# A change to a kernel

A Trainium2 kernel in raw Bass. Each change is traced through the code before it is run; then its result is given, and at the end why.

## The inputs

From the reference program:

~~~python
kernel_name = 'mk_decoder_preln_d2_seqx_r4_00baa5'
~~~

The reference program's inputs, by name, type and shape:

~~~text
x: float32 [2, 1024, 256]
ctx_768: float32 [2, 154, 192]
L0_attn_w_q: float32 [16, 16]
L0_attn_b_q: float32 [16, 16]
L0_attn_phi_q: float32 [16, 16]
L0_attn_w_k: float32 [16, 16]
L0_attn_b_k: float32 [16, 16]
L0_attn_phi_k: float32 [16, 16]
L0_attn_w_v: float32 [16, 16]
L0_attn_b_v: float32 [16, 16]
L0_attn_w_out: float32 [256]
L0_attn_b_out: float32 [256]
L0_xattn_ln1_g: float32 [256]
L0_xattn_ln1_b: float32 [256]
L0_xattn_ln2_g: float32 [192]
L0_xattn_ln2_b: float32 [192]
L0_xattn_Wq: float32 [256, 256]
L0_xattn_bq: float32 [256]
L0_xattn_Wk: float32 [192, 256]
L0_xattn_bk: float32 [256]
L0_xattn_Wv: float32 [192, 256]
L0_xattn_bv: float32 [256]
L0_xattn_Wo: float32 [256, 256]
L0_xattn_bo: float32 [256]
L0_ffn_gate_weight: float32 [8, 256]
L0_ffn_e_score_correction_bias: float32 [8]
L0_ffn_gate_proj: float32 [8, 128, 256]
L0_ffn_up_proj: float32 [8, 128, 256]
L0_ffn_down_proj: float32 [8, 256, 128]
L1_attn_q_w: float32 [256, 256]
L1_attn_q_b: float32 [256]
L1_attn_k_w: float32 [256, 256]
L1_attn_k_b: float32 [256]
L1_attn_v_w: float32 [256, 512]
L1_attn_v_b: float32 [512]
L1_attn_g_w: float32 [256, 512]
L1_attn_g_b: float32 [512]
L1_attn_o_w: float32 [512, 256]
L1_attn_o_b: float32 [256]
L1_xattn_Wq: float32 [256, 512]
L1_xattn_Wk: float32 [192, 512]
L1_xattn_Wv: float32 [192, 512]
L1_xattn_Wo: float32 [512, 256]
L1_xattn_bo: float32 [256]
L1_ffn_k0: bool [512, 1024]
L1_ffn_k1: bool [1024, 1024]
L1_ffn_k2: bool [1024, 256]
L1_ffn_s0: float32 []
L1_ffn_s1: float32 []
L1_ffn_s2: float32 []
~~~

## The kernel

This version passes the check below. Parts that the changes do not touch are left out, as marked.

~~~python
from contextlib import ExitStack
import math
import numpy as np
import concourse.bass as bass
from concourse import mybir
from concourse.alu_op_type import AluOpType as ALU
ACT = mybir.ActivationFunctionType
F32 = mybir.dt.float32
F16 = mybir.dt.float16
BF16 = mybir.dt.bfloat16
U8 = mybir.dt.uint8
AX_X = mybir.AxisListType.X
P = 128
B, S, D = 2, 1024, 256
NT = B * S // P
TB = S // P
H0, DH = 16, 16
EPS = 1e-5
TABLE = 1024
STEP = 2.0 * math.pi / TABLE
CURVE = STEP * STEP / 2.0
CURVE_OFF = (1.0 - CURVE / 4.0) / CURVE
ROUND1 = 1.5 * 2.0 ** 23
ROUND_TURN = ROUND1 * TABLE
MASKED = -1e15
P_BIAS = 7 * math.log(2.0)
V_SCALE = 2.0 ** -10
SIN_SCALE = float(np.nextafter(np.float32(STEP), np.float32(0)))
class Signals:
    def __init__(self, nc):
        self.nc, self.all = nc, []
    def new(self, name):
        self.all.append(self.nc.alloc_semaphore(name))
# ... lines 34 to 39 left out
class Tally:
    def __init__(self, eng, sem):
        self.eng, self.sem, self.base, self.seen = eng, sem, 0, 0
    def mark(self, ins):
        ins.then_inc(self.sem, 1)
        self.seen += 1
    def link(self, ins):
        self.mark(ins)
        self.eng.wait_ge(self.sem, self.base + self.seen)
    def enter(self, i, per):
        self.before = self.base + self.seen
        self.base, self.seen, self.per = self.before + i * per, 0, per
    def leave(self, n):
        assert self.seen == self.per, (self.seen, self.per)
        self.base, self.seen = self.before + n * self.per, 0
def wait(eng, sem, n):
    if not (isinstance(n, int) and n <= 0):
        eng.wait_ge(sem, n)
# ... lines 58 to 63 stand in the diff
        signals = ctx.enter_context(Signals(nc))
        sem = lambda n: signals.new(f"t_{n}")
        ps = lambda n, s, d=F32: ctx.enter_context(nc.psum_tensor(f"t_{n}", s, d))
        ident = sb("ident", [P, P])
        xn = sb("xn", [P, NT, H0, 2, DH])
        trow = sb("trow", [P, S])
        angle = sb("angle", [P, 2, 2 * S])
        frac = sb("frac", [P, 2, 2 * S])
        tmp = sb("tmp", [P, 2 * S])
        qk = sb("qk", [P, 2, 2, S])
        v1 = sb("v1", [P, B, H0, TB, DH + 1])
        pT = sb("pT", [P, RING, 512])
        oT = sb("oT", [P, 2, 512])
        ou = sb("ou", [P, 2, 512])
        of = sb("of", [P, 2, 512])
        st = sb("st", [P, NT, 6])
        sm = sb("sm", [P, 6, NT])
        params = sb("params", [6, D])
        twice = sb("twice", [6, H0, 2, DH])
        cols = sb("cols", [P, 4, 6])
        recs = sb("recs", [P, 4, 2])
        rows = sb("rows", [P, 4, D])
# ... lines 86 to 135 stand in the diff
            own.link(g.memset(ident[:], 0.0))
            g.affine_select(out=ident[:], in_=ident[:], compare_op=ALU.not_equal, fill=1.0, base=0,
                            pattern=[[-1, P]], channel_multiplier=1).then_inc(s_const, 1)
            g.memset(sm[:, 5, :], -0.5).then_inc(s_const, 1)
# ... lines 140 to 162 stand in the diff
            L = own.link
            v.memset(ot[0][:], 0.0).then_inc(ot_cleared, 1)
# ... lines 165 to 174 stand in the diff
                me, mo, qe, qo = (st[:, tiles, k] for k in (1, 4, 2, 5))
                s0, s1, s2, s3 = (sm[:, k, tiles] for k in range(4))
                L(v.tensor_tensor(s0, me, mo, ALU.subtract))
                L(v.tensor_tensor(s0, s0, s0, ALU.mult))
                L(v.tensor_tensor(s1, qe, qo, ALU.add))
                L(v.tensor_scalar(s0, s0, 0.25, EPS, ALU.mult, ALU.add))
# ... lines 181 to 186 stand in the diff
                                    ALU.subtract, ALU.mult).then_inc(xn_ready, 1)
            def gains(dst, w):
                L(v.scalar_tensor_tensor(dst, w, -1.0, w, ALU.mult, ALU.max))
                L(v.tensor_scalar(dst, dst, 1.0, None, ALU.add))
                L(v.reciprocal(dst, dst))
            def reduce_turns(a, f, t_, offset):
                L(v.tensor_scalar(a, a, TABLE / (2 * math.pi), offset, ALU.mult, ALU.add))
                L(v.tensor_scalar(t_, a, ROUND_TURN, ROUND_TURN, ALU.add, ALU.subtract))
# ... lines 195 to 229 stand in the diff
                sums = ot[j][:].rearrange("p (t h d) -> p t h d", t=4, h=4)
                dst = ou[:, g % 2, 256 * j:256 * j + 256].rearrange("p (t h d) -> p t h d", t=4, h=4)
                if 2 * g + j:
                    v.wait_ge(ot_free, 2 * g + j)
                L(v.reciprocal(rec[:], sums[:, :, :, DH]))
                v.tensor_tensor(dst, sums[:, :, :, 0:DH], rec[:].unsqueeze(3).broadcast_to((P, 4, 4, DH)), ALU.mult).then_inc(ot_free, 1)
            def pre_o(g):
                c = slice(64 * (g % 4), 64 * (g % 4) + 64)
                a, f = ou[:, g % 2, :], of[:, g % 2, :]
                a3 = a.rearrange("p (t d) -> p t d", d=64)
                v.wait_ge(ot_free, 2 * g + 2)
                L(v.tensor_tensor(a3, a3, rrow[:, 1, c].unsqueeze(1).broadcast_to((P, TB, 64)), ALU.mult))
                L(v.tensor_tensor(a3, a3, rows[:, 3, c].unsqueeze(1).broadcast_to((P, TB, 64)), ALU.add))
                reduce_turns(a, f, tmp[:, 0:512], TABLE / 8.0).then_inc(o_pre, 1)
            def post_o(g):
# ... lines 245 to 304 stand in the diff
                    a.wait_ge(weighed, free)
# ... lines 306 to 329 stand in the diff
                        turn_step(1)
# ... lines 331 to 347 stand in the diff
        def _(t):
            t.wait_ge(s_const, 5)
# ... lines 350 to 376 stand in the diff
                        pieces = PIECES[slot % SLOTS]
                        if part < len(pieces):
                            j, i, at, w = pieces[part]
                            r = slice(32 * h, 32 * h + 32)
                            q0 = 512 * j + 512 - w
                            last = t.matmul(sc[n % 2][:, 512 * k + at:512 * k + at + w], qk[r, g % 2, 1, P * i:P * i + P],
                                            qk[r, g % 2, 0, q0:q0 + w], start=(part == 0), stop=True, skip_group_check=True)
                last.then_inc(filled, 1)
            def weigh(slot):
                g, s = slot // SLOTS, slot % SLOTS
                b, c = g // 4, g % 4
# ... lines 388 to 394 stand in the diff
                    begins = (s, j) in ((0, 0), (2, 1))
                    if begins and g:
                        t.wait_ge(ot_free, 2 * (g - 1) + j + 1)
                    if begins and not g:
                        t.wait_ge(ot_cleared, 2)
                    for h in range(4):
                        last = t.matmul(ot[j][32 * h:32 * h + DH + 1, 512 - w:512], v1[:, b, 4 * c + h, i, :],
                                        pT[:, (4 * slot + h) % RING, at:at + w], start=begins, stop=(s == LAST_SLOT[j]), skip_group_check=True)
                last.then_inc(weighed, 1)
            def turn_o(g, j):
                t.wait_ge(ot_copied, 2 * g + j + 1)
# ... lines 406 to 430 stand in the diff
WGAIN = 64.0
XSCALE = 16.0
def at(i):
    return bass.ds(i, 1)
def cross_attention(nc, x, ins, L):
    NH = 1 if L == 0 else 8
    E = 256 if L == 0 else 512
    HD = E // NH
    EC = E // P
    SCALE = HD ** -0.5
    RW = P if NH == 1 else 32
    PW = P + RW
    G = 1 if NH == 1 else NH // 4
    BANKS = [(0, 1)] if NH == 1 else [(0, 3), (3, 6), (6, 8)]
    NB = len(BANKS)
    pre = f"L{L}_xattn_"
    with ExitStack() as ctx:
        sb = lambda n, s, d=F32: ctx.enter_context(nc.sbuf_tensor(f"c{L}_{n}", s, d))
        signals = ctx.enter_context(Signals(nc))
        sem = lambda n: signals.new(f"c{L}_{n}")
        ps = lambda n, s, d=F32: ctx.enter_context(nc.psum_tensor(f"c{L}_{n}", s, d))
        cT = sb("cT", [P, 2, B * CTX])
        cd = sb("cd", [P, 2, B * CTX])
        cs = sb("cs", [P, B * CTX])
# ... lines 455 to 457 left out
        kT, vT = sb("kT", [P, EC, B * CTX]), sb("vT", [P, EC, B * CTX])
        c16 = sb("c16", [P, 2, 2, B * CTX], F16)
        wk16, wv16 = sb("wk16", [P, 2, 2, E], F16), sb("wv16", [P, 2, 2, E], F16)
        wqT16, wo16 = sb("wqT16", [P, 2, EC, D], F16), sb("wo16", [P, 2, EC, D], F16)
        k16, v16 = sb("k16", [P, 2, EC, B * CTX], F16), sb("v16", [P, 2, EC, B * CTX], F16)
        vz = sb("vz", [P, 2, EC, B, P], F16)
        bias = sb("bias", [P, 4, EC])
# ... lines 465 to 468 left out
        half = sb("half", [P, B * CTX])
        minus = sb("minus", [P, 1])
        epsc = sb("epsc", [P, 1])
        row = sb("row", [1, 2, D + B * CTX])
        row16 = sb("row16", [1, 2, D + B * CTX], F16)
        A = sb("A", [P, 2, 2, B, NH * CTX], F16)
        VO = sb("VO", [P, 2, B, NH + G, D], F16)
# ... lines 476 to 478 left out
        xn = sb("xn", [P, 2, D])
# ... lines 480 to 486 left out
        NTP = 2 * (NH + G)
        pT = sb("pT", [P, 2, NTP, P], F16)
# ... lines 489 to 503 left out
        stats_ready, rs_ready, xn_ready = sem("stats_ready"), sem("rs_ready"), sem("xn_ready")
# ... lines 505 to 514 left out
        steps += [("VO", (b, h)) for b in range(B) for h in range(NH)]
        steps += [("VR", (b, g)) for b in range(B) for g in range(G)]
        def bank(i):
            return ([pso[:]] + [pss[:, k, :] for k in range(NB)] + [extra[:, k, :] for k in range(3 - NB)])[i % 4]
        PARTED = [i for i, (kind, _) in enumerate(steps) if kind in ("k", "v", "A", "VO", "VR")]
        VSTEP = steps.index(("v", 0))
        FULL = [i for i, (kind, _) in enumerate(steps) if kind in ("k", "v")]
        INPUTS = [(t_[0:r, c], p_[0:r, :, c], gain) for t_, p_, gain in ((cT, c16, 1.0), (wk, wk16, WGAIN), (wv, wv16, WGAIN))
                  for c, r in ((0, P), (1, CK - P))]
        INPUTS += [(wqT[:], wqT16[:], WGAIN), (wo[:], wo16[:], WGAIN)]
        def folded(kind, c):
            if kind == "A":
                h, dc = c
                gain = aff[:, dc, 0:1] if L == 0 else XSCALE / WGAIN
                two = lambda src: src[:, 0:B * CTX].rearrange("p (b k) -> p b k", b=B)
# ... lines 530 to 552 left out
        def _(sp):
            def halves(dst, src, sem):
                sp.dma_start(dst[:, 0, :], src[0:P]).then_inc(sem, 16)
                sp.dma_start(dst[0:CK - P, 1, :], src[P:CK]).then_inc(sem, 16)
            halves(cT, ins["ctxT"], s_ctx)
            halves(wk, ins[pre + "Wk"], s_wk)
            if L == 0:
                col = lambda nm: ins[pre + nm].rearrange("(c p) -> p c", p=P)
                for j, nm in enumerate(("bk", "bv", "bq")):
                    sp.dma_start(bias[:, j, :], col(nm), allow_slow_non_contiguous=True).then_inc(s_wk, 16)
                for j, nm in enumerate(("ln1_g", "ln1_b")):
                    sp.dma_start(aff[:, :, j], col(nm), allow_slow_non_contiguous=True).then_inc(s_wk, 16)
                for j, nm in enumerate(("ln2_g", "ln2_b")):
                    v_ = ins[pre + nm]
                    sp.dma_start(aff[:, 0, 2 + j:3 + j], v_[0:P].unsqueeze(1), allow_slow_non_contiguous=True).then_inc(s_wk, 16)
                    sp.dma_start(aff[0:CK - P, 1, 2 + j:3 + j], v_[P:CK].unsqueeze(1), allow_slow_non_contiguous=True).then_inc(s_wk, 16)
            halves(wv, ins[pre + "Wv"], s_wv)
            sp.dma_start(row[:, 0, 0:D], ins[pre + "bo"].unsqueeze(0)).then_inc(s_wo, 16)
            sp.dma_start(wqT[:], ins[pre + "WqT"].rearrange("(c p) d -> p c d", p=P)).then_inc(s_wo, 16)
            sp.dma_start(wo[:], ins[pre + "Wo"].rearrange("(c p) d -> p c d", p=P)).then_inc(s_wo, 16)
            if L == 0:
                sp.dma_start(wq[:], ins[pre + "Wq"].rearrange("(c p) d -> p c d", p=P)).then_inc(s_wo, 16)
        CTX_IN, WK_IN, WV_IN, WO_IN = 2 * 16, (2 if L else 11) * 16, 2 * 16, (3 if L else 4) * 16
        @block.gpsimd
        def _(g):
# ... lines 578 to 580 left out
            g.affine_select(out=id16[:], in_=id16[:], compare_op=ALU.not_equal, fill=1.0, base=0,
                            pattern=[[-1, P]], channel_multiplier=1).then_inc(s_c, 1)
# ... lines 583 to 625 left out
        def _(v):
# ... lines 627 to 629 left out
            if L == 0:
# ... lines 631 to 638 left out
                v.tensor_scalar(cs[:], bank(1)[:, 0:B * CTX], 1.0 / CK, EPS, ALU.mult, ALU.add).then_inc(spread, 1)
# ... lines 640 to 651 left out
            for n, (src, parts, gain) in enumerate(INPUTS):
                v.wait_ge(in_high, n + 1)
                v.scalar_tensor_tensor(parts[:, 1], src, gain, parts[:, 0], ALU.mult, ALU.subtract).then_inc(in_split, 1)
            def low_of(i):
                kind, c = steps[i]
# ... lines 657 to 659 left out
                v.tensor_tensor(parts[:, 1, c, :], full[:, c, :], parts[:, 0, c, :], ALU.subtract).then_inc(prod_used, 1)
            for i, (kind, c) in enumerate(steps):
# ... lines 662 to 664 left out
                if i in PARTED and kind not in "kv":
                    v.wait_ge(high_set, PARTED.index(i) + 1)
                    (hi, lo), of, gain = folded(kind, c)
                    v.scalar_tensor_tensor(lo, of(src), gain, hi, ALU.mult, ALU.subtract).then_inc(prod_used, 1)
                    continue
                v.wait_ge(prod, i + 1)
                if kind in "kv":
                    dst, parts = (kT, k16) if kind == "k" else (vT, v16)
                    add_ = bias[:, 0 if kind == "k" else 1, c:c + 1] if L == 0 else 0.0
                    v.tensor_scalar(dst[:, c, :], src[:, 0:B * CTX], 1.0 / WGAIN, add_, ALU.mult, ALU.add).then_inc(full_set, 1)
# ... lines 675 to 687 left out
            v.scalar_tensor_tensor(row16[:, 1, 0:D], row[:, 0, 0:D], XSCALE, row16[:, 0, 0:D], ALU.mult, ALU.subtract).then_inc(bo_ready, 1)
            def xrow(t):
                return x[:, at(t), :].rearrange("p a d -> p (a d)")
            def stats(t, q, fence):
                if inside(t):
                    own.mark(v.bn_stats(st[:, q, :], xrow(t)))
                    if fence:
                        v.wait_ge(s_v, own.base + own.seen)
# ... lines 696 to 699 left out
            def normalise(t, q):
                if inside(t):
                    v.wait_ge(rs_ready, t + 1)
                    wait(v, xt_turned, t - 1)
                    link(v.tensor_scalar(xn[:, q, :], xrow(t), mv[:, q, 0:1], rs[:, q, 2:3], ALU.subtract, ALU.mult))
                    link(v.tensor_copy(xh[:, q, 0, :], xn[:, q, :]))
                    v.tensor_tensor(xh[:, q, 1, :], xn[:, q, :], xh[:, q, 0, :], ALU.subtract).then_inc(xn_ready, 1)
# ... lines 707 to 712 left out
            def weights(t, q):
                if inside(t):
                    v.wait_ge(exp_done, NB * (t + 1))
                    link(v.reciprocal(tot[:, q, 1, :], tot[:, q, 0, :]))
                    v.tensor_tensor(pt[:, q], pt[:, q], tot[:, q, 1, :].unsqueeze(2).broadcast_to((P, NH, CTX)), ALU.mult).then_inc(w_full, 1)
            def weights_low(t, q):
                if inside(t):
# ... lines 720 to 722 left out
                    v.tensor_tensor(last[1], pt[:, q, :, P:CTX], first[1], ALU.subtract).then_inc(p_ready, 1)
# ... lines 724 to 746 left out
        def _(a):
            def exps(t, q):
                if inside(t):
                    for k, (h0, h1) in enumerate(BANKS):
                        a.wait_ge(max_ready, NB * t + k + 1)
                        wait(a, p_ready, t - 1)
                        for h in range(h0, h1):
                            last = a.activation(pt[:, q, h, :], pss[:, k, (h - h0) * CTX:(h - h0 + 1) * CTX], ACT.Exp,
                                                bias=mx[:, q, 1, h:h + 1], scale=SCALE / XSCALE, accum_out=tot[:, q, 0, h:h + 1])
                        last.then_inc(exp_done, 1)
            def copy_p(t, q):
                if inside(t):
                    wait(a, out_ready, t - 1)
                    done = 0
                    for k, ts in enumerate(TURNS):
                        a.wait_ge(p_turned, TBK * t + k + 1)
                        a.copy(pT[:, q, done:done + len(ts), :].rearrange("p a b -> p (a b)"), pst[:, k, 0:len(ts) * P]).then_inc(pt_ready, 1)
# ... lines 764 to 779 left out
            if L == 0:
                a.wait_ge(spread, 1)
                a.activation(half[:], cs[:], ACT.Sqrt).then_inc(scaled, 1)
            if L == 0:
                a.wait_ge(c_normed, 1)
            for n, (src, parts, gain) in enumerate(INPUTS):
# ... lines 786 to 790 left out
                a.mul(parts[:, 0], src, gain).then_inc(in_high, 1)
            for i in PARTED:
                kind, c = steps[i]
# ... lines 794 to 797 left out
                else:
                    a.wait_ge(prod, i + 1)
                    (hi, _), of, gain = folded(kind, c)
                    a.activation(hi, of(bank(i)), ACT.Copy, scale=gain).then_inc(high_set, 1)
            loop(a, body)
        @block.tensor
        def _(t_):
# ... lines 805 to 812 left out
            for i, (kind, c) in enumerate(steps):
# ... lines 814 to 828 left out
                elif kind in "kv":
                    w = wk16 if kind == "k" else wv16
                    if c == 0:
                        t_.wait_ge(in_split, 4 if kind == "k" else 6)
# ... lines 833 to 841 left out
                elif kind == "A":
                    h, dc = c
                    rows = [(slice(0, P), ec) for ec in range(EC)] if L == 0 else [(slice(64 * (h % 2), 64 * (h % 2) + 64), h // 2)]
                    last = parted(d[:, 0:B * CTX], [(wqT16[r, :, ec, P * dc:P * dc + P], k16[r, :, ec, :]) for r, ec in rows])
                elif kind == "VO":
                    b, h = c
                    rows = [(slice(0, P), ec) for ec in range(EC)] if L == 0 else [(slice(64 * (h % 2), 64 * (h % 2) + 64), h // 2)]
# ... lines 849 to 855 left out
            def turn_x(t, q):
                if inside(t):
                    t_.wait_ge(xn_ready, t + 1)
# ... lines 859 to 915 left out
NE = 8
WSCALE = 64.0
NBLK, BT = 4, 512
class Norm:
    def __init__(self, nc, ctx, signals, x, name, psx=None):
        sb = lambda n, s, d=F32: ctx.enter_context(nc.sbuf_tensor(f"{name}_{n}", s, d))
        sem = lambda n: signals.new(f"{name}_{n}")
        self.x = x
        self.st, self.sm = sb("st", [P, NT, 6]), sb("sm", [P, 5, NT])
        self.xn, self.xh = sb("xn", [P, 2, D]), sb("xh", [P, 2, 2, D], F16)
# ... lines 926 to 929 left out
        self.stat_done, self.xn_ready, self.turned, self.ready = sem("stat_done"), sem("xn_ready"), sem("turned"), sem("ready")
    def pool(self, g, own):
        own.link(g.memset(self.id16[:], 0.0))
        g.affine_select(out=self.id16[:], in_=self.id16[:], compare_op=ALU.not_equal, fill=1.0, base=0,
                        pattern=[[-1, P]], channel_multiplier=1).then_inc(self.made, 1)
# ... lines 935 to 937 left out
    def stats(self, v, own):
        x, st, sm, L = self.x, self.st, self.sm, own.link
        flat = lambda a: a.rearrange("p a d -> p (a d)")
# ... lines 941 to 997 left out
def experts(nc, x, ins):
    with ExitStack() as ctx:
        sb = lambda n, s, d=F32: ctx.enter_context(nc.sbuf_tensor(f"m_{n}", s, d))
        signals = ctx.enter_context(Signals(nc))
        sem = lambda n: signals.new(f"m_{n}")
        ps = lambda n, s, d=F32: ctx.enter_context(nc.psum_tensor(f"m_{n}", s, d))
# ... lines 1004 to 1008 left out
        bias = sb("bias", [P, NE])
# ... lines 1010 to 1014 left out
        after = sb("after", [P, NE, NE])
# ... lines 1016 to 1038 left out
        def _(g):
# ... lines 1040 to 1043 left out
            g.affine_select(out=after[:], in_=after[:], compare_op=ALU.is_gt, fill=0.0, base=0,
                            pattern=[[-1, NE], [1, NE]], channel_multiplier=0).then_inc(s_c, 1)
            own.link(g.affine_select(out=pick[:], in_=pick[:], compare_op=ALU.not_equal, fill=1.0 / WSCALE, base=0,
                                     pattern=[[-1, NE], [0, P]], channel_multiplier=1))
            g.affine_select(out=pick[:], in_=pick[:], compare_op=ALU.not_equal, fill=1.0 / WSCALE, base=-NE,
                            pattern=[[-1, NE], [0, P]], channel_multiplier=1).then_inc(s_c, 1)
# ... lines 1050 to 1054 left out
        def _(v):
# ... lines 1056 to 1095 left out
            def add(b):
                v.wait_ge(down, (b + 1) * NE)
                for j in range(4):
                    row = x[:, bass.ds(b * 4 + j, 1), :].rearrange("p a d -> p (a d)")
                    ins_ = v.scalar_tensor_tensor(row, acc[:, j, :], 1.0 / WSCALE, row, ALU.mult, ALU.add)
# ... lines 1101 to 1206 left out
HR, KD, VD = 16, 16, 32
# ... lines 1208 to 1211 left out
def tables():
    f = np.float32
    half = (f(1.0) / np.power(f(10000.0), np.linspace(0.0, 1.0, KD // 2, dtype=f))).astype(f)
    angle = np.repeat(half, 2)
    idx = np.arange(S, dtype=f)
    turn = (idx[:, None] * angle[None, :]).astype(f).astype(np.float64)
# ... lines 1218 to 1231 left out
class Rows:
    def __init__(self, nc, ctx, signals, x, name):
        sb = lambda n, s, d=F32: ctx.enter_context(nc.sbuf_tensor(f"{name}_{n}", s, d))
        sem = lambda n: signals.new(f"{name}_{n}")
        self.x = x
        self.st, self.sm = sb("st", [P, NT, 6]), sb("sm", [P, 5, NT])
        self.xn = sb("xn", [P, 2, D])
        self.xT = sb("xT", [P, 4, B * S], F16)
        self.ident = sb("ident", [P, P])
# ... lines 1241 to 1243 left out
    def pool(self, g, own):
        own.link(g.memset(self.ident[:], 0.0))
        g.affine_select(out=self.ident[:], in_=self.ident[:], compare_op=ALU.not_equal, fill=1.0, base=0,
                        pattern=[[-1, P]], channel_multiplier=1).then_inc(self.made, 1)
# ... lines 1248 to 1251 left out
        x, st, sm, L = self.x, self.st, self.sm, own.link
# ... lines 1253 to 1268 left out
    def turn(self, t_, t, ps):
# ... lines 1270 to 1280 left out
def retention(nc, x, ins):
    with ExitStack() as ctx:
        sb = lambda n, s, d=F32: ctx.enter_context(nc.sbuf_tensor(f"r_{n}", s, d))
        signals = ctx.enter_context(Signals(nc))
        sem = lambda n: signals.new(f"r_{n}")
        ps = lambda n, s, d=F32: ctx.enter_context(nc.psum_tensor(f"r_{n}", s, d))
# ... lines 1287 to 1291 left out
        rows = Rows(nc, ctx, signals, x, "rn")
# ... lines 1293 to 1316 left out
        tiny, tiny2 = sb("tiny", [P, 1]), sb("tiny2", [1, 1])
# ... lines 1318 to 1329 left out
        STEPS = range(-4, NT + 3)
# ... lines 1331 to 1358 left out
            def mask(t, j):
                if inside(t):
                    g.wait_ge(lo_done, 2 * t + j + 1)
                    for part in range(2):
                        blk = att[:, t % 2, part, 2 * j:2 * j + 2].rearrange("p h g m -> p (h g) m")
                        last = g.affine_select(out=blk, in_=blk, compare_op=ALU.is_ge, fill=0.0, base=0,
                                               pattern=[[0, 8], [1, P]], channel_multiplier=-1)
                    last.then_inc(masked, 1)
# ... lines 1367 to 1581 left out
            def weigh(t):
                if inside(t):
                    q = t % 2
                    t_.wait_ge(masked, 2 * t + 2)
                    t_.wait_ge(vlo_done, t + 1)
                    if t % TB:
                        t_.wait_ge(u_done, t)
                    wait(t_, sq_done, t)
                    wait(t_, cen_done, t)
                    for g in range(4):
                        bank, c0 = g // 2, 4 * VC * (g % 2)
                        if t % TB:
                            mm(pso[:, bank, c0:c0 + 4 * VC], qkT[:, q, 0, g, :], u[:, q, g].rearrange("p h d -> p (h d)"),
                               start=(g % 2 == 0), stop=False, skip_group_check=True)
                        for h in range(4):
                            for pa, pv in ((0, 0), (0, 1), (1, 0)):
                                last = mm(pso[:, bank, c0 + VC * h:c0 + VC * h + VC], att[:, q, pa, h, g, :], v16[:, q, pv, 4 * g + h, :],
                                          start=(t % TB == 0 and g % 2 == 0 and h + pa + pv == 0), stop=(pa == 1), skip_group_check=True)
                    last.then_inc(pv_done, 1)
# ... lines 1601 to 1694 left out
def signed_ffn(nc, x, ins):
    with ExitStack() as ctx:
        sb = lambda n, s, d=F32: ctx.enter_context(nc.sbuf_tensor(f"f_{n}", s, d))
        signals = ctx.enter_context(Signals(nc))
        sem = lambda n: signals.new(f"f_{n}")
        ps = lambda n, s, d=F32: ctx.enter_context(nc.psum_tensor(f"f_{n}", s, d))
# ... lines 1701 to 1841 left out
    flat = lambda n, *axes: np.ascontiguousarray(a[n].transpose(*axes))
# ... lines 1843 to 1860 left out
def kernel(**inputs):
# ... lines 1862 to 1865 left out
    ins = {n: nc.dram_tensor("in_" + n, v.shape, mybir.dt.from_np(v.dtype), kind="ExternalInput").ap() for n, v in arrays.items()}
# ... lines 1867 to 1870 left out
~~~

## The check

Each version is built for the chip and then run in the instruction-level simulator with its race detector on. The run must end, and the outputs must be finite and agree with the reference within bounds. A version can fail by a data race, a semaphore race, a deadlock, NaN or inf, wrong values, a read of memory that it has not written, or a refusal by the build. The simulator fills memory that was never written with NaN and refuses most reads of bytes that still belong to an earlier tile.

## Change 1, to the kernel above

~~~diff
--- before.py
+++ after.py
@@ -58,6 +58,9 @@
 QUADS, SLOTS, EXPS = 8, 9, 12
 RING = 24
 ROOT2 = math.sqrt(2.0)
+QUADS, SLOTS, EXPS = 8, 9, 12
+RING = 24
+ROOT2 = math.sqrt(2.0)
 def table_attention(nc, x, ins):
     with ExitStack() as ctx:
         sb = lambda n, s, d=F32: ctx.enter_context(nc.sbuf_tensor(f"t_{n}", s, d))
@@ -86,50 +89,52 @@
         rrow = sb("rrow", [P, 2, D])
         rec = sb("rec", [P, 4, 4])
         shift = sb("shift", [P, 1])
-        half = sb("half", [P, 1])
+        tiny = sb("tiny", [P, 1])
         sc = [ps(f"sc{i}", [P, 1536]) for i in range(2)]
         ot = [ps(f"ot{j}", [P, 512]) for j in range(2)]
-        s_x, s_par, s_const = sem("s_x"), sem("s_par"), sem("s_const")
+        s_x, s_par, s_row, s_const = sem("s_x"), sem("s_par"), sem("s_row"), sem("s_const")
+        s_x0 = [sem("s_x00"), sem("s_x01")]
         s_v, s_g = sem("s_v"), sem("s_g")
         var_ready, rs_ready, xn_ready = sem("var_ready"), sem("rs_ready"), sem("xn_ready")
-        par_twice, par_turned, recs_ready, ot_cleared = sem("par_twice"), sem("par_turned"), sem("recs_ready"), sem("ot_cleared")
+        par_twice, par_turned, recs_ready, gains_ready, ot_cleared = sem("par_twice"), sem("par_turned"), sem("recs_ready"), sem("gains_ready"), sem("ot_cleared")
         filled, stepped, masked, weighed = sem("filled"), sem("stepped"), sem("masked"), sem("weighed")
-        qk_pre, qk_waves, qk_ready = sem("qk_pre"), sem("qk_waves"), sem("qk_ready")
-        v_pre, v_waves, v_ready = sem("v_pre"), sem("v_waves"), sem("v_ready")
-        o_pre, o_waves, x1_ready = sem("o_pre"), sem("o_waves"), sem("x1_ready")
+        qk_pre, qk_waves, qk_bent, qk_ready = sem("qk_pre"), sem("qk_waves"), sem("qk_bent"), sem("qk_ready")
+        v_pre, v_waves, v_bent, v_ready = sem("v_pre"), sem("v_waves"), sem("v_bent"), sem("v_ready")
+        o_pre, o_waves, o_bent, x1_ready = sem("o_pre"), sem("o_waves"), sem("o_bent"), sem("x1_ready")
+        v_scaled = sem("v_scaled")
         ot_copied, ot_turned, ot_free = sem("ot_copied"), sem("ot_turned"), sem("ot_free")
         PIECES = [[(0, 0, 0, 512)], [(0, 1, 0, 384), (0, 3, 384, 128)], [(0, 2, 0, 256), (1, 6, 256, 256)],
                   [(1, 0, 0, 512)], [(1, 1, 0, 512)], [(1, 2, 0, 512)], [(1, 3, 0, 512)],
                   [(1, 4, 0, 512)], [(1, 5, 0, 384), (1, 7, 384, 128)]]
         DIAGONAL = {0: (0,), 1: (0, 384), 2: (0, 256), 7: (0,), 8: (0, 384)}
         LAST_SLOT = (2, 8)
-        STEPS = [("turn", 0)]
+        STEPS = [("turn", 0, 0), ("turn", 0, 1)]
         for g in range(QUADS):
             for e in range(EXPS):
                 if g == 0 and e == 2:
-                    STEPS.append(("turn", 1))
+                    STEPS.append(("turn", 1, None))
                 if e == 11 and g + 2 < QUADS:
-                    STEPS.append(("turn", g + 2))
-                STEPS.append(("exp", EXPS * g + e))
+                    STEPS.append(("turn", g + 2, None))
+                STEPS.append(("exp", EXPS * g + e, None))
         AT = {step: n for n, step in enumerate(STEPS)}
         def exps_for(slot):
             return (4 * slot + 3) // 3
+        def pieces_of(g, h=1):
+            return 1 + h if g == 0 else g + 2
         def masks_before(slot):
             return 5 * (slot // SLOTS) + sum(s in DIAGONAL for s in range(slot % SLOTS))
         block = ctx.enter_context(nc.Block())
         @block.sync
         def _(sp):
-            for b in range(B):
-                for h in range(2):
-                    t0 = TB * b + 4 * h
-                    sp.dma_start(x[:, t0:t0 + 4, :], ins["x"][b, 512 * h:512 * h + 512].rearrange("(t p) d -> p t d", p=P)).then_inc(s_x, 16)
-                if b == 0:
-                    for j, n in enumerate(("w_q", "b_q", "phi_q", "w_k", "b_k", "phi_k")):
-                        sp.dma_start(params[j:j + 1, :], ins["L0_attn_" + n].rearrange("h d -> (h d)").unsqueeze(0)).then_inc(s_par, 16)
+            for j, n in enumerate(("w_q", "b_q", "phi_q", "w_k", "b_k", "phi_k")):
+                sp.dma_start(params[j:j + 1, :], ins["L0_attn_" + n].rearrange("h d -> (h d)").unsqueeze(0)).then_inc(s_par, 16)
             for j, n in enumerate(("w_v", "b_v")):
-                sp.dma_start(rows[:, j, :], ins["L0_attn_" + n].rearrange("h d -> (h d)").partition_broadcast(P)).then_inc(s_par, 16)
+                sp.dma_start(rows[:, j, :], ins["L0_attn_" + n].rearrange("h d -> (h d)").partition_broadcast(P)).then_inc(s_row, 16)
             for j, n in enumerate(("w_out", "b_out")):
-                sp.dma_start(rows[:, 2 + j, :], ins["L0_attn_" + n].partition_broadcast(P)).then_inc(s_par, 16)
+                sp.dma_start(rows[:, 2 + j, :], ins["L0_attn_" + n].partition_broadcast(P)).then_inc(s_row, 16)
+            for h in range(2):
+                t0 = TB + 4 * h
+                sp.dma_start(x[:, t0:t0 + 4, :], ins["x"][1, 512 * h:512 * h + 512].rearrange("(t p) d -> p t d", p=P)).then_inc(s_x, 16)
         @block.gpsimd
         def _(g):
             own = Tally(g, s_g)
@@ -140,23 +145,54 @@
             own.link(g.memset(shift[:], 0.0))
             for h in range(4):
                 own.link(g.memset(shift[32 * h:32 * h + 16, :], TABLE / 4.0))
-            g.memset(half[:], 0.5).then_inc(s_const, 1)
+            g.memset(tiny[:], 0.0).then_inc(s_const, 1)
             g.iota(trow[:], [[1, S]], base=0, channel_multiplier=0,
                    allow_small_or_imprecise_dtypes=True).then_inc(s_const, 1)
             g.memset(v1[:, :, :, :, DH:DH + 1], 1.0 / (CURVE * ROOT2)).then_inc(s_const, 1)
             g.wait_ge(s_const, 5)
-            for b in range(B):
+            def inverse_root(b):
                 g.wait_ge(var_ready, b + 1)
                 g.tensor_tensor(sm[:, 4, TB * b:TB * b + TB], sm[:, 3, TB * b:TB * b + TB], sm[:, 5, 0:TB], ALU.pow).then_inc(rs_ready, 1)
-            for slot in range(QUADS * SLOTS):
-                if slot % SLOTS in DIAGONAL:
-                    at = 4 * slot % RING
-                    g.wait_ge(stepped, AT[("exp", exps_for(slot))] + 1)
-                    for c in DIAGONAL[slot % SLOTS]:
-                        blk = pT[:, at:at + 4, c:c + P]
-                        last = g.affine_select(out=blk, in_=blk, compare_op=ALU.is_ge, fill=0.0, base=0,
-                                               pattern=[[0, 4], [1, P]], channel_multiplier=-1)
-                    last.then_inc(masked, 1)
+            def mask(slot):
+                at = 4 * slot % RING
+                g.wait_ge(stepped, AT[("exp", exps_for(slot), None)] + 1)
+                for c in DIAGONAL[slot % SLOTS]:
+                    blk = pT[:, at:at + 4, c:c + P]
+                    last = g.affine_select(out=blk, in_=blk, compare_op=ALU.is_ge, fill=0.0, base=0,
+                                           pattern=[[0, 4], [1, P]], channel_multiplier=-1)
+                last.then_inc(masked, 1)
+            def bend(f, pre, n, done):
+                g.wait_ge(pre, n)
+                g.scalar_tensor_tensor(f, f, 1.0, f, ALU.add, ALU.mult).then_inc(done, 1)
+            def scale_v():
+                a = angle[:, 1, :].rearrange("p (t h d) -> p t h d", t=TB, d=DH)
+                a3 = angle[:, 1, :].rearrange("p (t d) -> p t d", d=D)
+                gain = rrow[:, 0, :].rearrange("p (h d) -> p h d", d=DH).unsqueeze(1).broadcast_to((P, TB, H0, DH))
+                g.wait_ge(gains_ready, 1)
+                g.wait_ge(xn_ready, TB)
+                own.link(g.tensor_tensor(a, xn[:, 0:TB, :, 0, :], gain, ALU.mult))
+                g.tensor_tensor(a3, a3, rows[:, 1, :].unsqueeze(1).broadcast_to((P, TB, D)), ALU.add).then_inc(v_scaled, 1)
+            inverse_root(0)
+            halves = lambda a: a.rearrange("p (k s) -> p k s", k=2)
+            for h in range(2):
+                bend(halves(frac[:, 0, :])[:, :, 512 * h:512 * h + 512], qk_pre, h + 1, qk_bent)
+                if h == 0:
+                    scale_v()
+            bend(frac[:, 1, :], v_pre, 1, v_bent)
+            inverse_root(1)
+            for q in range(QUADS):
+                for s in (0, 1, 2):
+                    mask(SLOTS * q + s)
+                if q >= 2:
+                    bend(of[:, q % 2, :], o_pre, q - 1, o_bent)
+                if q + 1 < QUADS:
+                    bend(frac[:, (q + 1) % 2, :], qk_pre, pieces_of(q + 1), qk_bent)
+                if q == 3:
+                    bend(frac[:, 1, :], v_pre, 2, v_bent)
+                for s in (7, 8):
+                    mask(SLOTS * q + s)
+            for q in (QUADS - 2, QUADS - 1):
+                bend(of[:, q % 2, :], o_pre, q + 1, o_bent)
         @block.vector
         def _(v):
             own = Tally(v, s_v)
@@ -165,10 +201,10 @@
             v.memset(ot[1][:], 0.0).then_inc(ot_cleared, 1)
             def both(row):
                 return row.rearrange("p (h d) -> p h d", d=DH).unsqueeze(2).broadcast_to((row.shape[0], H0, 2, DH))
-            def normalise(b):
+            def statistics(b):
                 tiles = slice(TB * b, TB * b + TB)
                 for h in range(2):
-                    v.wait_ge(s_x, 16 * (2 * b + h + 1))
+                    v.wait_ge(s_x if b else s_x0[h], 32 if b else 16)
                     for t in range(TB * b + 4 * h, TB * b + 4 * h + 4):
                         own.mark(v.bn_stats(st[:, t, :], x[:, t, :]))
                 v.wait_ge(s_v, own.seen)
@@ -181,6 +217,7 @@
                 v.scalar_tensor_tensor(s3, s1, 1.0 / D, s0, ALU.mult, ALU.add).then_inc(var_ready, 1)
                 L(v.tensor_tensor(s2, me, mo, ALU.add))
                 L(v.tensor_scalar(s2, s2, 0.5, None, ALU.mult))
+            def normalise(b):
                 v.wait_ge(rs_ready, b + 1)
                 for t in range(TB * b, TB * b + TB):
                     v.tensor_scalar(xn[:, t], both(x[:, t, :]), sm[:, 2, t:t + 1], sm[:, 4, t:t + 1],
@@ -195,35 +232,44 @@
                 L(v.tensor_tensor(a, a, t_, ALU.subtract))
                 L(v.tensor_scalar(t_, a, 0.5, ROUND1, ALU.subtract, ALU.add))
                 return v.scalar_tensor_tensor(f, t_, ROUND1, a, ALU.subtract, ALU.subtract)
-            def pre_qk(g):
-                a, f = angle[:, g % 2, :], frac[:, g % 2, :]
-                v.wait_ge(stepped, AT[("turn", g)] + 1)
+            def piece(a, h):
+                return a if h is None else a.rearrange("p (k s) -> p k s", k=2)[:, :, 512 * h:512 * h + 512]
+            def pre_qk(g, h=None):
+                a, f, t_ = (piece(b, h) for b in (angle[:, g % 2, :], frac[:, g % 2, :], tmp[:]))
+                lo, hi = (0, S) if h is None else (512 * h, 512 * h + 512)
+                v.wait_ge(stepped, AT[("turn", g, h)] + 1)
                 for k in range(2):
-                    ak = a[:, S * k:S * k + S]
-                    own.mark(v.scalar_tensor_tensor(ak, trow[:], cols[:, g % 4, 3 * k + 2:3 * k + 3], ak, ALU.mult, ALU.add))
+                    ak = angle[:, g % 2, S * k + lo:S * k + hi]
+                    own.mark(v.scalar_tensor_tensor(ak, trow[:, lo:hi], cols[:, g % 4, 3 * k + 2:3 * k + 3], ak, ALU.mult, ALU.add))
                 v.wait_ge(s_v, own.seen)
-                reduce_turns(a, f, tmp[:], shift[:]).then_inc(qk_pre, 1)
-            def post_qk(g):
-                v.wait_ge(qk_waves, g + 1)
+                reduce_turns(a, f, t_, shift[:]).then_inc(qk_pre, 1)
+            def post_qk(g, h=None):
+                n = pieces_of(g, h)
+                v.wait_ge(qk_waves, n)
+                v.wait_ge(qk_bent, n)
                 if g >= 2:
-                    v.wait_ge(filled, AT[("exp", EXPS * (g - 1) - 1)] + 1)
-                v.scalar_tensor_tensor(qk[:, g % 2].rearrange("p a s -> p (a s)"), frac[:, g % 2, :], CURVE_OFF, angle[:, g % 2, :],
-                                       ALU.add, ALU.mult).then_inc(qk_ready, 1)
+                    v.wait_ge(filled, AT[("exp", EXPS * (g - 1) - 1, None)] + 1)
+                v.scalar_tensor_tensor(piece(qk[:, g % 2].rearrange("p a s -> p (a s)"), h), piece(frac[:, g % 2, :], h), CURVE_OFF + 0.25,
+                                       piece(angle[:, g % 2, :], h), ALU.add, ALU.mult).then_inc(qk_ready, 1)
             def pre_v(b):
                 a, f = angle[:, 1, :], frac[:, 1, :]
                 a3 = a.rearrange("p (t d) -> p t d", d=D)
                 a4 = a.rearrange("p (t h d) -> p t h d", t=TB, d=DH)
                 gain = rrow[:, 0, :].rearrange("p (h d) -> p h d", d=DH).unsqueeze(1).broadcast_to((P, TB, H0, DH))
-                v.wait_ge(xn_ready, TB * b + TB)
-                L(v.tensor_tensor(a4, xn[:, TB * b:TB * b + TB, :, 0, :], gain, ALU.mult))
-                L(v.tensor_tensor(a3, a3, rows[:, 1, :].unsqueeze(1).broadcast_to((P, TB, D)), ALU.add))
+                if b == 0:
+                    v.wait_ge(v_scaled, 1)
+                else:
+                    v.wait_ge(xn_ready, TB * b + TB)
+                    L(v.tensor_tensor(a4, xn[:, TB * b:TB * b + TB, :, 0, :], gain, ALU.mult))
+                    L(v.tensor_tensor(a3, a3, rows[:, 1, :].unsqueeze(1).broadcast_to((P, TB, D)), ALU.add))
                 reduce_turns(a, f, tmp[:], TABLE / 8.0).then_inc(v_pre, 1)
             def post_v(b):
                 v.wait_ge(v_waves, b + 1)
+                v.wait_ge(v_bent, b + 1)
                 dst = v1[:, b, :, :, 0:DH]
                 for t in range(TB):
                     tile_ = lambda a: a[:, D * t:D * t + D].rearrange("p (h d) -> p h d", d=DH)
-                    ins_ = v.scalar_tensor_tensor(dst[:, :, t, :], tile_(frac[:, 1, :]), CURVE_OFF, tile_(angle[:, 1, :]), ALU.add, ALU.mult)
+                    ins_ = v.scalar_tensor_tensor(dst[:, :, t, :], tile_(frac[:, 1, :]), CURVE_OFF + 0.25, tile_(angle[:, 1, :]), ALU.add, ALU.mult)
                 ins_.then_inc(v_ready, 1)
             def front_o(g, j):
                 v.wait_ge(ot_turned, 2 * g + j + 1)
@@ -245,60 +291,70 @@
                 b, c = g // 4, 64 * (g % 4)
                 a = ou[:, g % 2, :]
                 v.wait_ge(o_waves, g + 1)
-                L(v.scalar_tensor_tensor(a, of[:, g % 2, :], CURVE_OFF, a, ALU.add, ALU.mult))
+                v.wait_ge(o_bent, g + 1)
+                L(v.scalar_tensor_tensor(a, of[:, g % 2, :], CURVE_OFF + 0.25, a, ALU.add, ALU.mult))
                 xs = x[:, TB * b:TB * b + TB, c:c + 64]
                 v.scalar_tensor_tensor(xs, a.rearrange("p (t d) -> p t d", d=64), CURVE * ROOT2, xs, ALU.mult, ALU.add).then_inc(x1_ready, 1)
+            statistics(0)
             v.wait_ge(s_const, 5)
-            v.wait_ge(s_par, 16 * 10)
+            v.wait_ge(s_par, 16 * 6)
             v.tensor_copy(twice[:], both(params[:])).then_inc(par_twice, 1)
             normalise(0)
             v.wait_ge(par_turned, 1)
-            L(v.tensor_copy(cols[:].rearrange("p a b -> p (a b)"), sc[1][:, 0:24]))
+            L(v.tensor_copy(cols[:].rearrange("p a b -> p (a b)"), sc[0][:, 1024:1048]))
             for k in range(2):
                 gains(recs[:, :, k], cols[:, :, 3 * k])
             v.tensor_copy(rec[:, 0, 0:1], recs[:, 0, 0:1]).then_inc(recs_ready, 1)
+            v.wait_ge(s_row, 16 * 4)
             gains(rrow[:, 0, :], rows[:, 0, :])
-            pre_qk(0)
+            v.tensor_copy(rec[:, 0, 1:2], rrow[:, 0, 0:1]).then_inc(gains_ready, 1)
+            pre_qk(0, 0)
+            pre_qk(0, 1)
+            post_qk(0, 0)
+            post_qk(0, 1)
             pre_v(0)
-            post_qk(0)
+            gains(rrow[:, 1, :], rows[:, 2, :])
+            statistics(1)
             post_v(0)
+            pre_qk(1)
+            post_qk(1)
             normalise(1)
-            gains(rrow[:, 1, :], rows[:, 2, :])
-            pre_qk(1)
-            for g in range(QUADS + 1):
-                if g:
-                    front_o(g - 1, 1)
-                    pre_o(g - 1)
+            for g in range(1, QUADS + 1):
+                front_o(g - 1, 0)
+                if g + 1 < QUADS:
+                    pre_qk(g + 1)
+                if g == 3:
+                    pre_v(1)
+                front_o(g - 1, 1)
+                pre_o(g - 1)
                 if g + 1 < QUADS:
                     post_qk(g + 1)
                 if g == 3:
                     post_v(1)
-                if g:
-                    post_o(g - 1)
-                if g < QUADS:
-                    front_o(g, 0)
-                if g + 2 < QUADS:
-                    pre_qk(g + 2)
-                if g == 2:
-                    pre_v(1)
+                if g >= 2:
+                    post_o(g - 2)
+            post_o(QUADS - 1)
             v.wait_ge(x1_ready, QUADS)
         @block.scalar
         def _(a):
+            for h in range(2):
+                a.dma_start(x[:, 4 * h:4 * h + 4, :], ins["x"][0, 512 * h:512 * h + 512].rearrange("(t p) d -> p t d", p=P)).then_inc(s_x0[h], 16)
             a.wait_ge(s_const, 5)
-            def turn_step(g):
-                n = AT[("turn", g)]
+            def turn_step(g, h=None):
+                n = AT[("turn", g, h)]
                 a.wait_ge(filled, n + 1)
                 a.wait_ge(recs_ready, 1)
                 if g >= 2:
-                    a.wait_ge(qk_ready, g - 1)
+                    a.wait_ge(qk_ready, pieces_of(g - 2))
                 if g % 2:
                     a.wait_ge(v_ready, 2 if g >= 5 else 1)
+                lo, hi = (0, S) if h is None else (512 * h, 512 * h + 512)
                 for k in range(2):
-                    last = a.activation(angle[:, g % 2, S * k:S * k + S], sc[n % 2][:, 0:S], ACT.Identity,
+                    last = a.activation(angle[:, g % 2, S * k + lo:S * k + hi], sc[n % 2][:, lo:hi], ACT.Identity,
                                         bias=cols[:, g % 4, 3 * k + 1:3 * k + 2], scale=recs[:, g % 4, k:k + 1])
                 last.then_inc(stepped, 1)
             def exp_step(e):
-                n = AT[("exp", e)]
+                n = AT[("exp", e, None)]
                 a.wait_ge(filled, n + 1)
                 free = (3 * e + 2 - RING) // 4 + 1
                 if free > 0:
@@ -306,24 +362,20 @@
                 at = 3 * e % RING
                 a.activation(pT[:, at:at + 3, :].rearrange("p a s -> p (a s)"), sc[n % 2][:], ACT.Exp,
                              scale=CURVE * CURVE / math.sqrt(2 * DH)).then_inc(stepped, 1)
-            def waves(pre, n, done, f, w):
+            def waves(pre, n, done, w):
                 a.wait_ge(pre, n)
-                a.activation(f, f, ACT.Square, bias=half[:])
                 a.activation(w, w, ACT.Sin, scale=SIN_SCALE).then_inc(done, 1)
-            def waves_qk(g):
-                waves(qk_pre, g + 1, qk_waves, frac[:, g % 2, :], angle[:, g % 2, :])
-            def waves_v(b):
-                waves(v_pre, b + 1, v_waves, frac[:, 1, :], angle[:, 1, :])
             def waves_o(g):
-                waves(o_pre, g + 1, o_waves, of[:, g % 2, :], ou[:, g % 2, :])
+                waves(o_pre, g + 1, o_waves, ou[:, g % 2, :])
             def copy_o(g, j):
                 a.wait_ge(weighed, SLOTS * g + LAST_SLOT[j] + 1)
                 if g:
                     a.wait_ge(ot_turned, 2 * (g - 1) + j + 1)
                 a.copy(oT[:, j, :], ot[j][:]).then_inc(ot_copied, 1)
-            turn_step(0)
-            waves_qk(0)
-            waves_v(0)
+            turn_step(0, 0)
+            turn_step(0, 1)
+            for h in range(2):
+                waves(qk_pre, h + 1, qk_waves, angle[:, 0, :].rearrange("p (k s) -> p k s", k=2)[:, :, 512 * h:512 * h + 512])
             for g in range(QUADS):
                 for e in range(EXPS):
                     if g == 0 and e == 2:
@@ -331,17 +383,20 @@
                     if e == 11 and g + 2 < QUADS:
                         turn_step(g + 2)
                     exp_step(EXPS * g + e)
-                    if e == 4 and g:
+                    if g == 0 and e == 5:
+                        waves(v_pre, 1, v_waves, angle[:, 1, :])
+                    if e == 5 and g:
                         copy_o(g - 1, 1)
-                    if e == 7:
-                        copy_o(g, 0)
                     if e == 8:
                         if g + 1 < QUADS:
-                            waves_qk(g + 1)
+                            waves(qk_pre, pieces_of(g + 1), qk_waves, angle[:, (g + 1) % 2, :])
                         if g == 3:
-                            waves_v(1)
-                        if g:
-                            waves_o(g - 1)
+                            waves(v_pre, 2, v_waves, angle[:, 1, :])
+                        if g >= 2:
+                            waves_o(g - 2)
+                    if e == 10:
+                        copy_o(g, 0)
+            waves_o(QUADS - 2)
             copy_o(QUADS - 1, 1)
             waves_o(QUADS - 1)
         @block.tensor
@@ -350,27 +405,27 @@
             t.wait_ge(par_twice, 1)
             flat = lambda ap: ap.rearrange("p h c d -> p (h c d)")
             for c in range(4):
-                last = t.transpose(sc[1][:, 6 * c:6 * c + 6], flat(twice[:, 4 * c:4 * c + 4]), ident[0:6, 0:6])
+                last = t.transpose(sc[0][:, 1024 + 6 * c:1030 + 6 * c], flat(twice[:, 4 * c:4 * c + 4]), ident[0:6, 0:6])
             last.then_inc(par_turned, 1)
-            def turn_step(g):
-                n = AT[("turn", g)]
+            def turn_step(g, h=None):
+                n = AT[("turn", g, h)]
                 b, c = g // 4, g % 4
                 if n >= 2:
                     t.wait_ge(stepped, n - 1)
-                for i in range(TB):
+                for i in range(TB) if h is None else range(4 * h, 4 * h + 4):
                     if g == 0:
                         t.wait_ge(xn_ready, i + 1)
                     last = t.transpose(sc[n % 2][:, P * i:P * i + P], flat(xn[:, TB * b + i, 4 * c:4 * c + 4]), ident[:])
                 last.then_inc(filled, 1)
             def exp_step(e):
-                n = AT[("exp", e)]
+                n = AT[("exp", e, None)]
                 g = e // EXPS
-                if e == 1:
+                if e == 0:
                     t.wait_ge(recs_ready, 1)
                 if n >= 2:
                     t.wait_ge(stepped, n - 1)
-                if e % EXPS == 0:
-                    t.wait_ge(qk_ready, g + 1)
+                if e % EXPS == 0 or e == 2:
+                    t.wait_ge(qk_ready, pieces_of(g, e // 2))
                 chunks = [((3 * e + k) // 4, (3 * e + k) % 4, k) for k in range(3)]
                 for part in range(2):
                     for slot, h, k in chunks:
@@ -388,7 +443,7 @@
                 if s in DIAGONAL:
                     t.wait_ge(masked, masks_before(slot) + 1)
                 else:
-                    t.wait_ge(stepped, AT[("exp", exps_for(slot))] + 1)
+                    t.wait_ge(stepped, AT[("exp", exps_for(slot), None)] + 1)
                 if s == 0 and g % 4 == 0:
                     t.wait_ge(v_ready, b + 1)
                 for j, i, at, w in PIECES[s]:
@@ -406,25 +461,33 @@
                 for i in range(4):
                     last = t.transpose(ot[j][:, P * i:P * i + P], oT[:, j, P * i:P * i + P], ident[:])
                 last.then_inc(ot_turned, 1)
-            LAG = 3
-            slot = 0
-            turns = []
-            for kind, k in STEPS:
-                if kind == "turn":
-                    turn_step(k)
-                    continue
-                exp_step(k)
-                g, e = k // EXPS, k % EXPS
-                if e == 6 and g:
-                    turn_o(g - 1, 1)
-                if e == 9:
-                    turn_o(g, 0)
-                while slot < QUADS * SLOTS and exps_for(slot) + LAG <= k:
-                    weigh(slot)
-                    slot += 1
-            while slot < QUADS * SLOTS:
-                weigh(slot)
-                slot += 1
+            turn_step(0, 0)
+            turn_step(0, 1)
+            for g in range(QUADS):
+                for e in range(EXPS):
+                    if g == 0 and e == 2:
+                        turn_step(1)
+                    if e == 11 and g + 2 < QUADS:
+                        turn_step(g + 2)
+                    exp_step(EXPS * g + e)
+                    if g and e == 0:
+                        turn_o(g - 1, 0)
+                    if g and e == 1:
+                        weigh(SLOTS * (g - 1) + 7)
+                    if g and e == 3:
+                        weigh(SLOTS * (g - 1) + 8)
+                    if e == (6 if g else 8):
+                        weigh(SLOTS * g)
+                    if g and e == 7:
+                        turn_o(g - 1, 1)
+                    if e == 10:
+                        for s in range(1, 6):
+                            weigh(SLOTS * g + s)
+                    if e == 11:
+                        weigh(SLOTS * g + 6)
+            for s in (7, 8):
+                weigh(SLOTS * (QUADS - 1) + s)
+            turn_o(QUADS - 1, 0)
             turn_o(QUADS - 1, 1)
 CTX, CK = 154, 192
 REST = CTX - P
~~~

### Trace

1. Hunks, in order.
   - Constants: QUADS, SLOTS, EXPS, RING and ROOT2 are repeated with the same values.
   - Allocation: `half` becomes `tiny`. New semaphores are s_row, s_x0[2], gains_ready, qk_bent, v_bent, o_bent and v_scaled.
   - STEPS: three-field tuples, with turn 0 split into two halves; `pieces_of` is new.
   - Sync: block 0 of x leaves this queue; w_v, b_v, w_out and b_out now count on s_row.
   - GpSimd: `inverse_root`, `mask`, `bend` on frac/of, and `scale_v` on angle[:, 1].
   - Vector: `statistics` split from `normalise`; pieces in pre_qk/post_qk; `pre_v(0)` waits v_scaled; CURVE_OFF + 0.25; new main order.
   - Scalar: x DMAs, split turn 0, Square dropped from `waves`, new positions of the waves and copies.
   - Tensor: parameter transposes in sc[0] columns 1024 to 1047, split turn 0, explicit weigh/turn_o schedule.

2. Constants and s_const. The five GpSimd increments are ident, sm[:, 5], tiny, trow and v1's last column, so `wait_ge(s_const, 5)` is met. `shift` is finished by own.link waits. Closed.

3. STEPS indices. turn(0,0)=0, turn(0,1)=1, exp 0=2, exp 1=3, turn 1=4, exp 2=5. The Scalar and Tensor loops both place turn 1 before exp 2 under `if g == 0 and e == 2`, and both place turn g+2 before exp 11 of a quad. The orders agree with AT.

4. Sync and x. Parameters give s_par 6*16=96, which is `v.wait_ge(s_par, 16 * 6)`. Rows give s_row 64, which is `16 * 4`. Block 1 of x gives s_x 32, and statistics(1) waits for 32 at both halves, so partial increments of two DMAs cannot satisfy it early. Block 0 has one semaphore per half, 16 each. The Trainium skill's DMA page says only the full count means the data landed; these waits ask for the full count. Closed.

5. Does `bend` preserve the arithmetic? (f + 1) * f = (f + 0.5)^2 - 0.25. The old Square with bias half gave (f + 0.5)^2. CURVE_OFF + 0.25 restores the missing quarter. All three readers (qk, v, o) carry the 0.25. All operands are SBUF, so the GpSimd ban on PSUM is respected. Closed.

6. Do the parameter transposes collide with turn 0 or exp 0? They lie in the third bank of sc[0] (floats 1024 to 1535). turn(0,0) writes sc[0] 0 to 511, the first bank; turn(0,1) has n=1 and writes sc[1] 512 to 1023. The next writer of the third bank is exp 0 (n=2, sc[0]). The Tensor engine now waits recs_ready at `if e == 0`, and recs_ready follows the linked copy of sc[0][:, 1024:1048]. Closed.

7. Does exp 0 or exp 1 read qk of the second half too early? Exp 0 covers slot 0 heads 0 to 2; exp 1 covers slot 0 head 3 and slot 1 heads 0 and 1. Slot 1 pieces (0,1) and (0,3) use queries up to 511 and key blocks 1 and 3, all below column 512. Exp 2 reaches slot 2 head 0, whose (1,6) piece needs queries 768 to 1023; it waits pieces_of(0,1)=2. Quad 1 waits 3, equal to the third post_qk. Closed.

8. Early Vector chain. statistics(0) raises var_ready; GpSimd inverse_root(0) raises rs_ready; normalise(0) raises xn_ready to 8. The Tensor engine turns halves, Scalar writes angle[:, 0] and stepped reaches 2. pre_qk(0,0) and pre_qk(0,1) raise qk_pre to 2. GpSimd bends half 0, runs scale_v after gains_ready 1, raises v_scaled to 1, then bends half 1. Scalar, before its loop, runs the two qk waves. post_qk(0,0) and post_qk(0,1) bring qk_ready to 2. pre_v(0) finds v_scaled 1 and raises v_pre to 1. No cycle so far.

9. Next on Vector: statistics(1), whose inputs come from Sync alone, then post_v(0). It begins `v.wait_ge(v_waves, b + 1)`, that is v_waves >= 1, then v_bent >= 1. GpSimd supplies v_bent with `bend(frac[:, 1, :], v_pre, 1, v_bent)`, since its queue is past both halves. Who supplies v_waves? The old `waves_v(0)` stood before the Scalar loop and is removed. The first increment is now `if g == 0 and e == 5: waves(v_pre, 1, v_waves, angle[:, 1, :])`, after exp 5 of quad 0.

10. What must Scalar pass before that line? exp 0 and exp 1 run: filled reaches 4 and no weighed count is needed, since free for e=1 is (3+2-24)//4+1 = -4. At e=2 comes turn_step(1). Its waits are filled >= 5, recs_ready >= 1, and, because `g % 2` is 1, `a.wait_ge(v_ready, 2 if g >= 5 else 1)`, so v_ready >= 1.

11. Who raises v_ready? The printed increment is `ins_.then_inc(v_ready, 1)` at the end of post_v. The first is post_v(0), which sits at step 9 waiting for v_waves >= 1. So Scalar at turn_step(1) waits on Vector's post_v(0), and Vector waits on a Scalar instruction queued behind turn_step(1).

12. Can anything break the loop? `v_scaled` is a separate name and does not raise v_ready. The second v waves are at g == 3, later still on Scalar. The Trainium skill's PSUM page states that the ScalarE and VectorE queues are strict FIFO, so e == 5 cannot overtake e == 2. The wait itself protects angle[:, 1], which holds batch 0's v, and cannot be met early.

13. Other engines at that point: Tensor has filled turn 1 and may fill exp 2, then stops because stepped stays at 4. GpSimd has issued the v bend and waits at inverse_root(1) or mask(0). Nothing there touches v_waves or v_ready.

14. Remaining places, briefly. turn 3 needs only v_ready 1. turn 5 at quad 3, e=11 needs v_ready 2, and the second v waves stand at quad 3, e=8, ahead of it, so that place has the right order. turn 2 and later wait pieces_of(g-2), which matches qk_ready.

15. Weighing. No earlier race or unwritten read was found before the stop, and no printed operand is plainly refused; GpSimd scalar_tensor_tensor is the only slightly uncertain one at build. The wait cycle between turn_step(1) and post_v(0) is met on every schedule in quad 0, before any output. The forecast is a hang.

Verdict before the run: it deadlocks (chance of passing: 3 in 100).

### Result

The version was refused by the build.

~~~text
ValueError: I-89: Engine Pool is invalid for TensorScalarPtr instruction. Must be DVE. A scalar_tensor_tensor runs only on the Vector engine (DVE), and the compiler refuses the program. Use nc.vector.scalar_tensor_tensor
  line 1892, in program: table_attention(nc, x, ins)
  line 138, in table_attention: @block.gpsimd
  line 178, in _: bend(halves(frac[:, 0, :])[:, :, 512 * h:512 * h + 512], qk_pre, h + 1, qk_bent)
  line 166, in bend: g.scalar_tensor_tensor(f, f, 1.0, f, ALU.add, ALU.mult).then_inc(done, 1)
~~~

## Trying a fix

The build refuses `g.scalar_tensor_tensor` in `bend`, line 166, first reached from line 178: that instruction runs only on the Vector engine. Every `bend` call meets the same refusal. The change caused it by moving the Square from Scalar to GpSimd as `(f + 1) * f`. A repair that keeps `bend` on GpSimd must use operations GpSimd accepts; `tensor_tensor` already serves `inverse_root`. Adding 0.5 from the otherwise unused `tiny`, then squaring in place, needs no scratch. It gives `(f + 0.5)^2`, so the three readers must drop their extra 0.25. Behind the refusal stands the cycle of steps 9 to 12: `turn_step(1)` at e == 2 needs `v_ready`, whose `post_v(0)` needs the v waves queued at e == 5. Those waves must precede `turn_step(1)`; e == 1 suffices.

~~~diff
--- before.py
+++ after.py
@@ -146,5 +146,5 @@
             for h in range(4):
                 own.link(g.memset(shift[32 * h:32 * h + 16, :], TABLE / 4.0))
-            g.memset(tiny[:], 0.0).then_inc(s_const, 1)
+            g.memset(tiny[:], 0.5).then_inc(s_const, 1)
             g.iota(trow[:], [[1, S]], base=0, channel_multiplier=0,
                    allow_small_or_imprecise_dtypes=True).then_inc(s_const, 1)
@@ -164,5 +164,7 @@
             def bend(f, pre, n, done):
                 g.wait_ge(pre, n)
-                g.scalar_tensor_tensor(f, f, 1.0, f, ALU.add, ALU.mult).then_inc(done, 1)
+                mid = tiny[:] if len(f.shape) == 2 else tiny[:].unsqueeze(2)
+                own.link(g.tensor_tensor(f, f, mid.broadcast_to(tuple(f.shape)), ALU.add))
+                g.tensor_tensor(f, f, f, ALU.mult).then_inc(done, 1)
             def scale_v():
                 a = angle[:, 1, :].rearrange("p (t h d) -> p t h d", t=TB, d=DH)
@@ -250,5 +252,5 @@
                 if g >= 2:
                     v.wait_ge(filled, AT[("exp", EXPS * (g - 1) - 1, None)] + 1)
-                v.scalar_tensor_tensor(piece(qk[:, g % 2].rearrange("p a s -> p (a s)"), h), piece(frac[:, g % 2, :], h), CURVE_OFF + 0.25,
+                v.scalar_tensor_tensor(piece(qk[:, g % 2].rearrange("p a s -> p (a s)"), h), piece(frac[:, g % 2, :], h), CURVE_OFF,
                                        piece(angle[:, g % 2, :], h), ALU.add, ALU.mult).then_inc(qk_ready, 1)
             def pre_v(b):
@@ -270,5 +272,5 @@
                 for t in range(TB):
                     tile_ = lambda a: a[:, D * t:D * t + D].rearrange("p (h d) -> p h d", d=DH)
-                    ins_ = v.scalar_tensor_tensor(dst[:, :, t, :], tile_(frac[:, 1, :]), CURVE_OFF + 0.25, tile_(angle[:, 1, :]), ALU.add, ALU.mult)
+                    ins_ = v.scalar_tensor_tensor(dst[:, :, t, :], tile_(frac[:, 1, :]), CURVE_OFF, tile_(angle[:, 1, :]), ALU.add, ALU.mult)
                 ins_.then_inc(v_ready, 1)
             def front_o(g, j):
@@ -293,5 +295,5 @@
                 v.wait_ge(o_waves, g + 1)
                 v.wait_ge(o_bent, g + 1)
-                L(v.scalar_tensor_tensor(a, of[:, g % 2, :], CURVE_OFF + 0.25, a, ALU.add, ALU.mult))
+                L(v.scalar_tensor_tensor(a, of[:, g % 2, :], CURVE_OFF, a, ALU.add, ALU.mult))
                 xs = x[:, TB * b:TB * b + TB, c:c + 64]
                 v.scalar_tensor_tensor(xs, a.rearrange("p (t d) -> p t d", d=64), CURVE * ROOT2, xs, ALU.mult, ALU.add).then_inc(x1_ready, 1)
@@ -384,5 +386,5 @@
                         turn_step(g + 2)
                     exp_step(EXPS * g + e)
-                    if g == 0 and e == 5:
+                    if g == 0 and e == 1:
                         waves(v_pre, 1, v_waves, angle[:, 1, :])
                     if e == 5 and g:
~~~

GpSimd now issues only `tensor_tensor` in `bend`, with a wait between its two in-place operations, and the readers use the constant that fits a plain square. `pre_v(0)` needs nothing from the Scalar exps, so the v waves at e == 1 let `post_v(0)` finish and `turn_step(1)` proceed. The new risks are the broadcast of `tiny` to three shapes and a further race in the rewritten schedule; the recounted waits for later quads close, which favours a pass. Chance of passing: 77 in 100.

The patched version passed the check.

The run passes, so `tensor_tensor` with the broadcast of `tiny` builds on GpSimd and the schedule ends with right values (the patched version was not run on a chip). The patch cures the refusal. It gives up the single-instruction `bend`: each call now has two operations and a wait between them. Moving the v waves to e == 1 was not tested alone. `turn_step(1)` could instead move behind e == 5, in STEPS and in the Scalar and Tensor loops.

## Why change 1 failed

The rule comes from the message: `scalar_tensor_tensor` runs only on the Vector engine. The refusal falls while the program is being built, so no wait is ever evaluated.

In the kernel before the change, the printed `scalar_tensor_tensor` calls in `table_attention` are on `v`, and the squaring was a Scalar `ACT.Square` with `bias=half[:]`. The cause is removed; the check is not merely silenced.

On a chip. The build refuses this version, so no program exists and nothing reaches a chip.

The trace in hindsight. Step 5 went wrong. For `bend` it tested the arithmetic and the memory ("All operands are SBUF, so the GpSimd ban on PSUM is respected. Closed.") and assumed that the instruction exists on GpSimd. Step 15 then called it "the only slightly uncertain one at build" and still forecast a hang, so the verdict named the wrong kind of failure. A legality test by engine was owed: the printed `scalar_tensor_tensor` calls of the earlier kernel are all on `v`, while the printed GpSimd compute calls there are `memset`, `iota`, `affine_select` and `tensor_tensor`. A build refusal also precedes any hang.

The cycle of steps 9 to 12 follows from the code but was never run by itself. The patched version issues the first v `waves` after exp 1, ahead of `turn_step(1)`, so it lacks the cycle.

Step 13 is off: `statistics(1)` precedes `post_v(0)`, so GpSimd passes `inverse_root(1)` and mask(0) (`stepped` 4) and would stop at mask(1), which needs 6.

To carry over. When a change moves work to GpSimd, check each instruction kind and its operation against that engine before tracing waits: `scalar_tensor_tensor` is refused there, while `tensor_tensor` with `ALU.add`, `ALU.mult` or `ALU.pow` on the float32 SBUF operands of this kernel builds.
